# Row-by-row kernel mixing for the first two images, two of image 0's input transforms moved to GpSimd, and the semaphore counts that follow

A Trainium2 kernel in raw Bass, reviewed for correctness before it was run.

## The reference

~~~python
import numpy as np
import jax
import jax.numpy as jnp
def _softmax(x, axis=-1):
    return jax.nn.softmax(x, axis=axis)
def _gelu(x):
    return jax.nn.gelu(x, approximate=True)
def _silu(x):
    return jax.nn.silu(x)
def _sigmoid(x):
    return jax.nn.sigmoid(x)
def _layernorm(x, axis=-1, eps=1e-05):
    m = jnp.mean(x, axis=axis, keepdims=True)
    v = jnp.var(x, axis=axis, keepdims=True)
    return (x - m) / jnp.sqrt(v + eps)
def _scatter_add(tgt, idx, src, axis=0):
    return tgt.at[idx].add(src)
def _segment_sum(src, seg, n):
    return jax.ops.segment_sum(src, seg, n)
kernel_name = 'mk_conv_preact_d2_conv_nchw256_r2_5adcac'
def setup_inputs(seed: int=0):
    np.random.seed(seed)
    _w = jnp.asarray
    def _rec_inputs():
        import jax
        import jax.numpy as jnp
        _gk = jax.random.key(seed)
        x = -0.0003929 + 0.9999 * jax.random.normal(jax.random.fold_in(_gk, 1), (16, 128, 32, 32), jnp.float32)
        return x
    x = _rec_inputs()
    def _L0_conv_setup():
        import jax, jax.numpy as jnp
        import numpy as np
        from jax import lax
        BN_EPS = 1e-05
        key = jax.random.key(seed)
        ks = jax.random.split(key, 4)
        B, C1, H, W = (16, 128, 32, 32)
        E, C2, K = (4, 128, 3)
        x = jax.random.normal(ks[0], (B, C1, H, W), dtype=jnp.float32)
        w_route = jax.random.normal(ks[1], (E, C1), dtype=jnp.float32) * 0.02
        b_route = jnp.zeros((E,), dtype=jnp.float32)
        w_experts = jax.random.normal(ks[2], (E, C2, C1, K, K), dtype=jnp.float32) * 0.02
        bn_gamma = jnp.ones((C2,), dtype=jnp.float32)
        bn_beta = jnp.zeros((C2,), dtype=jnp.float32)
        bn_mean = jnp.zeros((C2,), dtype=jnp.float32)
        bn_var = jnp.ones((C2,), dtype=jnp.float32)
        return {'x': x, 'w_route': w_route, 'b_route': b_route, 'w_experts': w_experts, 'bn_gamma': bn_gamma, 'bn_beta': bn_beta, 'bn_mean': bn_mean, 'bn_var': bn_var}
    _L0_conv_all = _L0_conv_setup()
    _L0_conv_in = {k: v for k, v in _L0_conv_all.items() if k in ('w_route', 'b_route', 'w_experts', 'bn_gamma', 'bn_beta', 'bn_mean', 'bn_var')}
    del _L0_conv_all
    def _L1_conv_setup():
        import jax, jax.numpy as jnp
        import numpy as np
        key = jax.random.key(seed)
        kx, kw = jax.random.split(key)
        x = jax.random.normal(kx, (32, 128, 56, 56), dtype=jnp.float32)
        W = jax.random.normal(kw, (128, 128, 3, 3), dtype=jnp.float32)
        return {'x': x, 'W': W}
    _L1_conv_all = _L1_conv_setup()
    _L1_conv_in = {k: v for k, v in _L1_conv_all.items() if k in ('W',)}
    del _L1_conv_all
    return {'x': x, 'L0_conv_w_route': _L0_conv_in['w_route'], 'L0_conv_b_route': _L0_conv_in['b_route'], 'L0_conv_w_experts': _L0_conv_in['w_experts'], 'L0_conv_bn_gamma': _L0_conv_in['bn_gamma'], 'L0_conv_bn_beta': _L0_conv_in['bn_beta'], 'L0_conv_bn_mean': _L0_conv_in['bn_mean'], 'L0_conv_bn_var': _L0_conv_in['bn_var'], 'L1_conv_W': _L1_conv_in['W']}
def reference(x, L0_conv_w_route, L0_conv_b_route, L0_conv_w_experts, L0_conv_bn_gamma, L0_conv_bn_beta, L0_conv_bn_mean, L0_conv_bn_var, L1_conv_W):
    import jax
    import jax.numpy as jnp
    def _L0_conv_ref(x, w_route, b_route, w_experts, bn_gamma, bn_beta, bn_mean, bn_var):
        import jax, jax.numpy as jnp
        import numpy as np
        from jax import lax
        BN_EPS = 1e-05
        pooled = jnp.mean(x, axis=(2, 3))
        routing = jax.nn.sigmoid(pooled @ w_route.T + b_route)
        E, Co, Ci, kh, kw = w_experts.shape
        w = w_experts.reshape(E * Co, Ci, kh, kw)
        pad = kh // 2
        y = lax.conv_general_dilated(x, w, window_strides=(1, 1), padding=[(pad, pad), (pad, pad)], dimension_numbers=('NCHW', 'OIHW', 'NCHW'))
        B, _, Ho, Wo = y.shape
        y = y.reshape(B, E, Co, Ho, Wo)
        out = jnp.einsum('beohw,be->bohw', y, routing)
        inv = bn_gamma / jnp.sqrt(bn_var + BN_EPS)
        out = out * inv[None, :, None, None] + (bn_beta - bn_mean * inv)[None, :, None, None]
        return jax.nn.silu(out)
    def _L1_conv_ref(x, W):
        import jax, jax.numpy as jnp
        import numpy as np
        Wb = jnp.sign(W)
        out = jax.lax.conv_general_dilated(x, Wb, window_strides=(1, 1), padding=((1, 1), (1, 1)), rhs_dilation=(1, 1), dimension_numbers=('NCHW', 'OIHW', 'NCHW'), feature_group_count=1)
        return out
    def _gn(v, G=32, eps=1e-05):
        B_, C_, H_, W_ = v.shape
        g = v.reshape(B_, G, C_ // G, H_, W_)
        m = jnp.mean(g, axis=(2, 3, 4), keepdims=True)
        s = jnp.var(g, axis=(2, 3, 4), keepdims=True)
        return ((g - m) / jnp.sqrt(s + eps)).reshape(v.shape)
    def _ln_c(v, eps=1e-06):
        m = jnp.mean(v, axis=1, keepdims=True)
        s = jnp.var(v, axis=1, keepdims=True)
        return (v - m) / jnp.sqrt(s + eps)
    def _ln_t(v, eps=1e-05):
        m = jnp.mean(v, axis=-1, keepdims=True)
        s = jnp.var(v, axis=-1, keepdims=True)
        return (v - m) / jnp.sqrt(s + eps)
    def _to_tokens(v):
        B_, C_, H_, W_ = v.shape
        return v.reshape(B_, C_, H_ * W_).transpose(0, 2, 1)
    def _from_tokens(t, like):
        B_, C_, H_, W_ = like.shape
        return t.transpose(0, 2, 1).reshape(B_, C_, H_, W_)
    x = x + _L0_conv_ref(_gn(x), L0_conv_w_route, L0_conv_b_route, L0_conv_w_experts, L0_conv_bn_gamma, L0_conv_bn_beta, L0_conv_bn_mean, L0_conv_bn_var)
    x = x + _L1_conv_ref(_gn(x), L1_conv_W)
    return x
_drawn_inputs = setup_inputs
def setup_inputs(seed=0):
    import zlib
    import numpy as np
    out = dict(_drawn_inputs(seed))
    spreads = {'L0_conv_b_route': (0.0, 0.381),
     'L0_conv_bn_gamma': (1.0, 0.2),
     'L0_conv_bn_beta': (0.0, 0.1),
     'L0_conv_bn_mean': (0.0, 0.1),
     'L0_conv_bn_var': (1.0, 0.2)}
    factors = {'L0_conv_w_route': 52.774}
    for name, (base, spread) in spreads.items():
        noise = np.random.default_rng([zlib.crc32(name.encode()), seed]).standard_normal(out[name].shape)
        drawn = base * np.exp(spread * noise) if base else spread * noise
        out[name] = jnp.asarray(drawn.astype(out[name].dtype))
    for name, factor in factors.items():
        out[name] = (out[name] * factor).astype(out[name].dtype)
    return out
~~~

## The kernel before

This version passed the check below.

~~~python
from contextlib import ExitStack
import numpy as np
import concourse.bass as bass
from concourse import mybir
F32 = mybir.dt.float32
F16 = mybir.dt.float16
ALU = mybir.AluOpType
ACT = mybir.ActivationFunctionType
AX_X = mybir.AxisListType.X
B, C, H, W = 16, 128, 32, 32
E, K = 4, 3
HW = H * W
GROUPS = 32
GSIZE = C // GROUPS
PH, PW = H + 2, W + 2
TILES = H // 2
NU = 4
KCO = K * C
BANK = 512
GN_EPS = 1e-5
BN_EPS = 1e-5
ACT_SCALE = 256.0
MORDER = (1, 2, 0, 3)
MIX_PARTS = ((slice(1, 2), slice(2, 3), slice(0, NU, 3)), (slice(1, 2), slice(2, 3), slice(0, NU, 3)))
MIX_PART_OF = (0, 1, 2, 2)
IN, MID = 0, 1
SQ = 32
SG = SQ // GSIZE
WARM = (6, 14)
P_GAMMA, P_BETA, P_MEAN, P_VAR, P_WROUTE, P_BROUTE, P_COLS = 0, 1, 2, 3, 4, 8, 12
def build(nc, x, w_experts, w_sign, params, out):
    x_v = x.rearrange("b c h w -> b c (h w)")
    out_v = out.rearrange("b c h w -> b c (h w)")
    we_v = w_experts.rearrange("p k e x o -> p k e (x o)")
    ws_v = w_sign.rearrange("p y x o -> p (y x o)")
    with ExitStack() as ctx:
        def sb(name, shape, dt=F32):
            return ctx.enter_context(nc.sbuf_tensor(name, shape, dt))
        def psum(name, shape):
            return ctx.enter_context(nc.psum_tensor(name, shape, F32))
        def sem(name):
            return ctx.enter_context(nc.semaphore(name))
        X = sb("X", [C, B * HW])
        UE = sb("UE", [C, E, NU, KCO])
        g1 = sb("g1", [C, E, KCO])
        gsum = sb("gsum", [C, E, KCO])
        U = [sb(f"U{p}", [C, NU, KCO]) for p in range(2)]
        xn = sb("xn", [C, PH, PW])
        V = [sb(f"V{p}", [C, NU, TILES, PW]) for p in range(2)]
        m1s = sb("m1s", [C, BANK])
        m12 = sb("m12", [C, 2, BANK])
        y = sb("y", [C, H, W])
        hn = sb("hn", [C, HW])
        hi = [sb(f"hi{p}", [C, PH, PW], F16) for p in range(2)]
        lo = [sb(f"lo{p}", [C, PH, PW], F16) for p in range(2)]
        ws_raw = sb("ws_raw", [C, K * KCO])
        ws_pos = sb("ws_pos", [C, K * KCO], F16)
        ws_neg = sb("ws_neg", [C, K * KCO], F16)
        ws = sb("ws", [C, K * KCO], F16)
        prm = sb("prm", [C, P_COLS])
        ones = sb("ones", [C, C])
        nhalf = sb("nhalf", [C, 2])
        bn_ve = sb("bn_ve", [C, 1])
        bn_rs = sb("bn_rs", [C, 1])
        bn_scale = sb("bn_scale", [C, 1])
        bn_mscale = sb("bn_mscale", [C, 1])
        bn_shift = sb("bn_shift", [C, 1])
        stat = sb("stat", [C, 2 * SQ])
        nmean = sb("nmean", [C, 2])
        statT = sb("statT", [C, 2 * SQ])
        gsumT = sb("gsumT", [C, SG])
        dev2T = sb("dev2T", [C, SQ])
        spreadT = sb("spreadT", [C, SQ])
        gspreadT = sb("gspreadT", [C, SG])
        normT = sb("normT", [C, 3 * SQ])
        norm = sb("norm", [C, 3 * SQ])
        rstd = sb("rstd", [C, 2])
        gbias = sb("gbias", [C, 2])
        mean, var = stat[:, 0:2], stat[:, SQ:SQ + 2]
        ve, ngmean, dev_in = norm[:, 0:2], norm[:, SQ:SQ + 2], norm[:, 2 * SQ + IN:2 * SQ + IN + 1]
        contrib = sb("contrib", [C, E])
        pooled = sb("pooled", [C, E])
        bshare = sb("bshare", [C, E])
        wroute = sb("wroute", [C, E])
        junk = sb("junk", [C, HW])
        th = sb("th", [C, E])
        warm_out = sb("warm_out", [C, 1])
        hsum = sb("hsum", [C, 1])
        route = [sb(f"route{p}", [C, E]) for p in range(2)]
        pm = [psum(f"pm{k}", [C, BANK]) for k in range(NU)]
        pc = psum("pc", [C, 2, BANK])
        ps_route = psum("ps_route", [C, BANK])
        ps_warm = psum("ps_warm", [C, BANK])
        ps_logits = ps_route[:, 0:E]
        x_loaded = [sem("x_loaded0"), sem("x_loaded1")]
        we_loaded = [sem(f"we_loaded{e}") for e in range(E)]
        ws_loaded = sem("ws_loaded")
        prm_loaded = sem("prm_loaded")
        stored = sem("stored")
        zeroed = sem("zeroed")
        bn_ve_ready = sem("bn_ve_ready")
        bn_rs_ready = sem("bn_rs_ready")
        bn_ready = sem("bn_ready")
        g1_halved = sem("g1_halved")
        gsum_ready = sem("gsum_ready")
        ue_ready = sem("ue_ready")
        ws_ready = sem("ws_ready")
        mean_in_ready = sem("mean_in_ready")
        mean_mid_ready = sem("mean_mid_ready")
        nmean_in_ready = sem("nmean_in_ready")
        nmean_mid_ready = sem("nmean_mid_ready")
        var_in_ready = sem("var_in_ready")
        var_mid_ready = sem("var_mid_ready")
        statT_ready = sem("statT_ready")
        gsumT_ready = sem("gsumT_ready")
        dev2T_ready = sem("dev2T_ready")
        spreadT_ready = sem("spreadT_ready")
        gspreadT_ready = sem("gspreadT_ready")
        normT_ready = sem("normT_ready")
        norm_ready = sem("norm_ready")
        rstd_ready = sem("rstd_ready")
        gbias_ready = sem("gbias_ready")
        contrib_ready = sem("contrib_ready")
        pooled_ready = sem("pooled_ready")
        plogits_ready = sem("plogits_ready")
        route_prm_ready = sem("route_prm_ready")
        tanh_ready = sem("tanh_ready")
        route_ready = sem("route_ready")
        xn_ready = sem("xn_ready")
        v_ready = sem("v_ready")
        mix_first = sem("mix_first")
        mixed = sem("mixed")
        m_ready = sem("m_ready")
        m1_copied = sem("m1_copied")
        m12_ready = sem("m12_ready")
        y_ready = sem("y_ready")
        silu_ready = sem("silu_ready")
        h_ready = sem("h_ready")
        hn_ready = sem("hn_ready")
        hi_ready = sem("hi_ready")
        lo_ready = sem("lo_ready")
        conv_ready = sem("conv_ready")
        out_ready = sem("out_ready")
        def img(i):
            return X[:, bass.ts(i, HW)]
        def has(i):
            return not isinstance(i, int) or 0 <= i < B
        def wait(eng, s, n):
            if not isinstance(n, int) or n > 0:
                eng.wait_ge(s, n)
        def at(i, n):
            return isinstance(i, int) and i == n
        def apart(eng):
            eng.wait_ge(prm_loaded, 16)
        def chained(t):
            return has(t + 2) or has(t)
        def parts_before(i):
            if isinstance(i, int):
                return sum(len(MIX_PARTS[j]) if j < len(MIX_PARTS) else 1 for j in range(i))
            return i + sum(len(parts) - 1 for parts in MIX_PARTS)
        def mixed_by(i):
            return (E - 1) * parts_before(i + 1)
        def pipeline(eng, step):
            lo_t, hi_t = 2, B - 2
            for t in range(-2, lo_t):
                step(t, t % 2)
            with eng.Fori(lo_t, hi_t - 1, 2) as t:
                step(t, 0)
                step(t + 1, 1)
            for t in range(hi_t, B + 2):
                step(t, t % 2)
        block = ctx.enter_context(nc.Block())
        @block.sync
        def _(sp):
            def load(i, p):
                sp.dma_start(img(i), x_v[i, :, :]).then_inc(x_loaded[p], 16)
            load(0, 0)
            sp.dma_start(prm[:], params).then_inc(prm_loaded, 16)
            for e in range(E):
                sp.dma_start(UE[:, e, 0, :], we_v[:, 0, e, :]).then_inc(we_loaded[e], 16)
                sp.dma_start(UE[:, e, NU - 1, :], we_v[:, 2, e, :]).then_inc(we_loaded[e], 16)
                sp.dma_start(g1[:, e, :], we_v[:, 1, e, :]).then_inc(we_loaded[e], 16)
            load(1, 1)
            sp.dma_start(ws_raw[:], ws_v).then_inc(ws_loaded, 16)
            with sp.Fori(2, B - 1, 2) as i:
                for p in range(2):
                    sp.wait_ge(x_loaded[p], i * 8)
                    load(i + p, p)
            with sp.Fori(0, B - 1) as i:
                sp.wait_ge(out_ready, i + 1)
                sp.dma_start(out_v[i, :, :], img(i)).then_inc(stored, 16)
            for half in range(2):
                sp.wait_ge(out_ready, B + half)
                cols = slice(half * BANK, (half + 1) * BANK)
                sp.dma_start(out_v[B - 1, :, cols], img(B - 1)[:, cols]).then_inc(stored, 16)
            sp.wait_ge(stored, 16 * (B + 1))
        @block.gpsimd
        def _(pool):
            nc.gpsimd.memset(nhalf[:], -0.5).then_inc(zeroed, 1)
            nc.gpsimd.memset(ones[:], 1.0).then_inc(zeroed, 1)
            for buf in (xn, *hi, *lo):
                nc.gpsimd.memset(buf[:, 0:PH:PH - 1, :], 0.0).then_inc(zeroed, 1)
                nc.gpsimd.memset(buf[:, 1:PH - 1, 0:PW:PW - 1], 0.0).then_inc(zeroed, 1)
            nc.gpsimd.memset(stat[:], 0.0).then_inc(zeroed, 1)
            for p in range(2):
                nc.gpsimd.memset(V[p][:].rearrange("p k t w -> p (k t) w")[:, :, 0:PW:PW - 1], 0.0).then_inc(zeroed, 1)
            pool.wait_ge(zeroed, 1)
            pool.wait_ge(bn_ve_ready, 1)
            nc.gpsimd.tensor_tensor(bn_rs[:], bn_ve[:], nhalf[:, 0:1], ALU.pow).then_inc(bn_rs_ready, 1)
            def expert(e):
                pool.wait_ge(we_loaded[e], 48)
                nc.gpsimd.tensor_tensor(gsum[:, e, :], UE[:, e, 0, :], UE[:, e, NU - 1, :], ALU.add) \
                  .then_inc(gsum_ready, 1)
            def sign_weights():
                pool.wait_ge(ws_loaded, 16)
                nc.gpsimd.tensor_scalar(ws_pos[:], ws_raw[:], 0.0, None, ALU.is_gt).then_inc(ws_ready, 1)
                nc.gpsimd.tensor_scalar(ws_neg[:], ws_raw[:], 0.0, None, ALU.is_lt).then_inc(ws_ready, 1)
                pool.wait_ge(ws_ready, 2)
                nc.gpsimd.tensor_tensor(ws[:], ws_pos[:], ws_neg[:], ALU.subtract).then_inc(ws_ready, 1)
            def step(t, p):
                if at(t, -2):
                    expert(0)
                    expert(1)
                if at(t, -1):
                    expert(2)
                    expert(3)
                if at(t, 0):
                    sign_weights()
                if chained(t):
                    pool.wait_ge(norm_ready, t + 3)
                    nc.gpsimd.tensor_tensor(rstd[:], ve, nhalf[:], ALU.pow).then_inc(rstd_ready, 1)
            pipeline(pool, step)
        @block.tensor
        def _(pe):
            def warm(products):
                for n in range(products):
                    nc.tensor.matmul(ps_warm[:, 0:C], ones[:], ones[:], start=True, stop=True)
            def route_logits(i):
                if has(i):
                    pe.wait_ge(pooled_ready, i + 1)
                    nc.tensor.matmul(ps_logits, ones[:], pooled[:], start=True, stop=True) \
                      .then_inc(plogits_ready, 1)
            def condconv_row(t, p, n):
                if not has(t):
                    return
                k = MORDER[n]
                pe.wait_ge(v_ready, NU * t + n + 1)
                if isinstance(t, int) and t < len(MIX_PARTS):
                    pe.wait_ge(mixed, (E - 1) * (parts_before(t) + MIX_PART_OF[n] + 1))
                elif n == 0:
                    pe.wait_ge(mixed, mixed_by(t))
                if k == 1:
                    wait(pe, m1_copied, t)
                elif k == 2:
                    wait(pe, m12_ready, 2 * t)
                else:
                    wait(pe, y_ready, 2 * t - (1 if k == 0 else 0))
                for kx in range(K):
                    mm = nc.tensor.matmul(pm[k][:], U[p][:, k, kx * C:(kx + 1) * C],
                                          V[p][:, k, :, kx:kx + W], start=(kx == 0), stop=(kx == K - 1))
                mm.then_inc(m_ready, 1)
            def sign_conv(i, p, n):
                part, half, tap = n // (2 * K * K), n // (K * K) % 2, n % (K * K)
                ky, kx = tap // K, tap % K
                if n == 0:
                    pe.wait_ge(hi_ready, i + 1)
                    wait(pe, out_ready, i)
                if n == 2 * K * K:
                    pe.wait_ge(lo_ready, i + 1)
                r = half * (H // 2) + ky
                mm = nc.tensor.matmul(pc[:, half, :], ws[:, tap * C:(tap + 1) * C],
                                      (hi, lo)[part][p][:, r:r + H // 2, kx:kx + W],
                                      start=(part == 0 and tap == 0), stop=(part == 1 and tap == K * K - 1))
                if part == 1 and tap == K * K - 1:
                    mm.then_inc(conv_ready, 1)
            def step(t, p):
                if at(t, -2) or at(t, -1):
                    if at(t, -1):
                        warm(WARM[0])
                    route_logits(t + 1)
                    if at(t, -1):
                        warm(WARM[1])
                    return
                for n in range(NU):
                    condconv_row(t, p, n)
                    if n == (1 if at(t, 0) else 0):
                        route_logits(t + 1)
                if at(t, 1):
                    pe.wait_ge(ws_ready, 3)
                if has(t - 1):
                    for n in range(4 * K * K):
                        sign_conv(t - 1, 1 - p, n)
            pe.wait_ge(zeroed, 2)
            pe.wait_ge(prm_loaded, 16)
            pipeline(pe, step)
        @block.scalar
        def _(act):
            def stats_in(i, p):
                if has(i):
                    apart(act)
                    act.wait_ge(x_loaded[p], 16 * (i // 2 + 1) if isinstance(i, int) else 8 * (i - p) + 16)
                    wait(act, statT_ready, i)
                    nc.scalar.activation(junk[:], img(i), ACT.Identity, scale=1.0 / HW,
                                         accum_out=mean[:, IN:IN + 1]).then_inc(mean_in_ready, 1)
                    act.wait_ge(mean_in_ready, i + 1)
                    channel_var(i, IN, nmean_in_ready, var_in_ready)
            def stats_mid(i):
                if has(i):
                    act.wait_ge(mean_mid_ready, i + 1)
                    act.wait_ge(statT_ready, i + 2)
                    channel_var(i, MID, nmean_mid_ready, var_mid_ready)
            def channel_var(i, col, nmean_ready, var_ready):
                c = slice(col, col + 1)
                nc.scalar.activation(nmean[:, c], mean[:, c], ACT.Copy, scale=-HW ** -0.5).then_inc(nmean_ready, 1)
                apart(act)
                act.wait_ge(nmean_ready, i + 1)
                nc.scalar.activation(junk[:], img(i), ACT.Square, bias=nmean[:, c], scale=HW ** -0.5,
                                     accum_out=var[:, c]).then_inc(var_ready, 1)
            def normalise(i):
                if has(i):
                    apart(act)
                    act.wait_ge(gbias_ready, i + 1)
                    nc.scalar.activation(xn[:, 1:1 + H, 1:1 + W],
                                         img(i).rearrange("p (h w) -> p h w", h=H), ACT.Identity,
                                         bias=gbias[:, IN:IN + 1], scale=rstd[:, IN:IN + 1]).then_inc(xn_ready, 1)
            def routing(i, p):
                if has(i):
                    act.wait_ge(plogits_ready, i + 1)
                    nc.scalar.activation(th[:], ps_logits, ACT.Tanh, scale=0.5).then_inc(tanh_ready, 1)
                    act.wait_ge(tanh_ready, i + 1)
                    if not isinstance(i, int) or i >= 2:
                        act.wait_ge(mixed, mixed_by(i - 2))
                    nc.scalar.activation(route[p][:], th[:], ACT.Copy, bias=0.5, scale=0.5).then_inc(route_ready, 1)
            def mix(i, p):
                if has(i):
                    act.wait_ge(route_ready, i + 1)
                    if at(i, 0):
                        act.wait_ge(ue_ready, 2)
                        for rows in MIX_PARTS[0]:
                            nc.scalar.activation(U[p][:, rows, :], UE[:, 0, rows, :], ACT.Copy,
                                                 scale=route[p][:, 0:1]).then_inc(mix_first, 1)
                        return
                    wait(act, m_ready, NU * (i - 1))
                    nc.scalar.activation(U[p][:].rearrange("p k n -> p (k n)"),
                                         UE[:, 0, :, :].rearrange("p k n -> p (k n)"), ACT.Copy,
                                         scale=route[p][:, 0:1]).then_inc(mix_first, 1)
            def split(i, p):
                if has(i):
                    apart(act)
                    act.wait_ge(gbias_ready, i + 3)
                    nc.scalar.activation(hi[p][:, 1:1 + H, 1:1 + W],
                                         img(i).rearrange("p (h w) -> p h w", h=H), ACT.Identity,
                                         bias=gbias[:, MID:MID + 1], scale=rstd[:, MID:MID + 1]).then_inc(hi_ready, 1)
                    nc.scalar.activation(hn[:], img(i), ACT.Identity, bias=gbias[:, MID:MID + 1],
                                         scale=rstd[:, MID:MID + 1]).then_inc(hn_ready, 1)
            def halve_g1(e):
                act.wait_ge(we_loaded[e], 48)
                nc.scalar.mul(g1[:, e, :], g1[:, e, :], 0.5).then_inc(g1_halved, 1)
            def copy_m1(i):
                if has(i):
                    act.wait_ge(m_ready, NU * i + 1)
                    wait(act, m12_ready, 2 * i)
                    nc.scalar.copy(m1s[:], pm[1][:]).then_inc(m1_copied, 1)
            def silu(i):
                if has(i):
                    act.wait_ge(y_ready, 2 * i + 2)
                    nc.scalar.activation(y[:], y[:], ACT.Silu, bias=bn_shift[:, 0:1],
                                         scale=bn_scale[:, 0:1]).then_inc(silu_ready, 1)
            def step(t, p):
                if at(t, -1):
                    for e in range(E - 1):
                        halve_g1(e)
                if at(t, 0):
                    copy_m1(t)
                normalise(t + 1)
                if at(t, -1):
                    halve_g1(E - 1)
                routing(t + 1, 1 - p)
                mix(t + 1, 1 - p)
                if not at(t, 0):
                    copy_m1(t)
                split(t - 1, 1 - p)
                stats_in(t + 2, p)
                if at(t, 0):
                    act.wait_ge(bn_ready, 4)
                silu(t)
                stats_mid(t)
            act.wait_ge(zeroed, 1)
            nc.scalar.activation(warm_out[:], nhalf[:, 0:1], ACT.Silu)
            act.wait_ge(zeroed, 15)
            pipeline(act, step)
        @block.vector
        def _(dve):
            v = nc.vector
            def chain_start(t):
                if not chained(t):
                    return
                n = t + 3
                groups = lambda ap: ap.rearrange("p (g k) -> p g k", k=GSIZE)
                spread_out = lambda ap: ap[:].unsqueeze(2).to_broadcast([C, SG, GSIZE])
                devT = normT[:, 2 * SQ:3 * SQ]
                if has(t + 2):
                    dve.wait_ge(var_in_ready, t + 3)
                if has(t):
                    dve.wait_ge(mean_mid_ready, t + 1)
                    dve.wait_ge(var_mid_ready, t + 1)
                v.transpose(statT[:], stat[:]).then_inc(statT_ready, 1)
                dve.wait_ge(statT_ready, n)
                v.tensor_reduce(gsumT[:], groups(statT[:, 0:SQ]), AX_X, ALU.add).then_inc(gsumT_ready, 1)
                dve.wait_ge(gsumT_ready, n)
                v.scalar_tensor_tensor(out=groups(devT), in0=spread_out(gsumT), scalar=-1.0 / GSIZE,
                                       in1=groups(statT[:, 0:SQ]), op0=ALU.mult, op1=ALU.add) \
                 .then_inc(normT_ready, 1)
                v.tensor_scalar(groups(normT[:, SQ:2 * SQ]), spread_out(gsumT), -1.0 / GSIZE, None, ALU.mult) \
                 .then_inc(normT_ready, 1)
                dve.wait_ge(normT_ready, 3 * n - 2)
                v.tensor_tensor(dev2T[:], devT, devT, ALU.mult).then_inc(dev2T_ready, 1)
                dve.wait_ge(dev2T_ready, n)
                v.tensor_tensor(spreadT[:], dev2T[:], statT[:, SQ:2 * SQ], ALU.add).then_inc(spreadT_ready, 1)
                dve.wait_ge(spreadT_ready, n)
                v.tensor_reduce(gspreadT[:], groups(spreadT[:]), AX_X, ALU.add).then_inc(gspreadT_ready, 1)
                dve.wait_ge(gspreadT_ready, n)
                v.tensor_scalar(groups(normT[:, 0:SQ]), spread_out(gspreadT), 1.0 / (GSIZE * ACT_SCALE ** 2),
                                GN_EPS / ACT_SCALE ** 2, ALU.mult, ALU.add).then_inc(normT_ready, 1)
                dve.wait_ge(normT_ready, 3 * n)
                v.transpose(norm[:], normT[:]).then_inc(norm_ready, 1)
            def chain_end(t):
                if not chained(t):
                    return
                dve.wait_ge(rstd_ready, t + 3)
                v.tensor_tensor(gbias[:], ngmean, rstd[:], ALU.mult).then_inc(gbias_ready, 1)
                if has(t + 2):
                    v.tensor_scalar(contrib[:], wroute[:], dev_in, rstd[:, IN:IN + 1], ALU.mult, ALU.mult) \
                     .then_inc(contrib_ready, 1)
                    dve.wait_ge(contrib_ready, t + 3)
                    v.tensor_tensor(pooled[:], contrib[:], bshare[:], ALU.add).then_inc(pooled_ready, 1)
            def expert(e, k):
                if k == 1:
                    dve.wait_ge(gsum_ready, e + 1)
                    dve.wait_ge(g1_halved, e + 1)
                v.scalar_tensor_tensor(out=UE[:, e, k, :], in0=gsum[:, e, :], scalar=0.5, in1=g1[:, e, :],
                                       op0=ALU.mult, op1=ALU.add if k == 1 else ALU.subtract).then_inc(ue_ready, 1)
            def transform(i, p, k):
                if not has(i):
                    return
                if k == MORDER[0]:
                    dve.wait_ge(xn_ready, i + 1)
                    wait(dve, m_ready, NU * (i - 1))
                a, b, op = ((0, 2, ALU.subtract), (1, 2, ALU.add), (2, 1, ALU.subtract), (1, 3, ALU.subtract))[k]
                v.tensor_tensor(V[p][:, k, :, 1:1 + W], xn[:, a:a + H - 1:2, 1:1 + W],
                                xn[:, b:b + H - 1:2, 1:1 + W], op).then_inc(v_ready, 1)
            def mix_part(i, n):
                rows = MIX_PARTS[i][n]
                dve.wait_ge(mix_first, n + 1 if i == 0 else len(MIX_PARTS[0]) + i)
                dve.wait_ge(ue_ready, 2 * E - (1 if i == 0 and n == 0 else 0))
                for e in range(1, E):
                    if e > 1:
                        dve.wait_ge(mixed, (E - 1) * (parts_before(i) + n) + e - 1)
                    v.scalar_tensor_tensor(out=U[i][:, rows, :], in0=UE[:, e, rows, :], scalar=route[i][:, e:e + 1],
                                           in1=U[i][:, rows, :], op0=ALU.mult, op1=ALU.add).then_inc(mixed, 1)
            def mix(i, p, e):
                if has(i):
                    if e == 1:
                        dve.wait_ge(mix_first, i + len(MIX_PARTS[0]))
                    else:
                        dve.wait_ge(mixed, mixed_by(i) - E + e)
                    u = U[p][:].rearrange("p k n -> p (k n)")
                    v.scalar_tensor_tensor(out=u, in0=UE[:, e, :, :].rearrange("p k n -> p (k n)"),
                                           scalar=route[p][:, e:e + 1], in1=u, op0=ALU.mult, op1=ALU.add) \
                     .then_inc(mixed, 1)
            def low_part(i, p):
                if has(i):
                    dve.wait_ge(hn_ready, i + 1)
                    dve.wait_ge(hi_ready, i + 1)
                    wait(dve, conv_ready, 2 * i - 2)
                    v.tensor_tensor(lo[p][:, 1:1 + H, 1:1 + W], hn[:].rearrange("p (h w) -> p h w", h=H),
                                    hi[p][:, 1:1 + H, 1:1 + W], ALU.subtract).then_inc(lo_ready, 1)
            def inverse(i, part):
                if not has(i):
                    return
                rows = y[:].rearrange("p (t two) w -> p two t w", two=2)
                view = lambda ap: ap.rearrange("p (t w) -> p t w", t=TILES)
                if part == 0:
                    dve.wait_ge(m1_copied, i + 1)
                    dve.wait_ge(m_ready, NU * i + 2)
                    wait(dve, y_ready, 2 * i)
                    v.tensor_tensor(m12[:, 0, :], m1s[:], pm[2][:], ALU.add).then_inc(m12_ready, 1)
                    v.tensor_tensor(m12[:, 1, :], m1s[:], pm[2][:], ALU.subtract).then_inc(m12_ready, 1)
                elif part == 1:
                    dve.wait_ge(m12_ready, 2 * i + 1)
                    dve.wait_ge(m_ready, NU * i + 3)
                    v.tensor_tensor(rows[:, 0, :, :], view(m12[:, 0, :]), view(pm[0][:]), ALU.add).then_inc(y_ready, 1)
                else:
                    dve.wait_ge(m12_ready, 2 * i + 2)
                    dve.wait_ge(m_ready, NU * i + 4)
                    v.tensor_tensor(rows[:, 1, :, :], view(m12[:, 1, :]), view(pm[3][:]), ALU.subtract) \
                     .then_inc(y_ready, 1)
            def residual(i):
                if has(i):
                    dve.wait_ge(silu_ready, i + 1)
                    v.scalar_tensor_tensor(out=img(i), in0=y[:].rearrange("p h w -> p (h w)"), scalar=1.0, in1=img(i),
                                           op0=ALU.mult, op1=ALU.add, accum_out=hsum[:]).then_inc(h_ready, 1)
                    dve.wait_ge(h_ready, i + 1)
                    v.tensor_scalar(mean[:, MID:MID + 1], hsum[:], 1.0 / HW, None, ALU.mult).then_inc(mean_mid_ready, 1)
            def output(i):
                if has(i):
                    dve.wait_ge(conv_ready, 2 * i + 2)
                    v.scalar_tensor_tensor(out=img(i), in0=pc[:].rearrange("p a n -> p (a n)"),
                                           scalar=1.0 / ACT_SCALE, in1=img(i), op0=ALU.mult, op1=ALU.add) \
                     .then_inc(out_ready, 1)
            def output_last():
                for half in range(2):
                    dve.wait_ge(conv_ready, 2 * B - 1 + half)
                    part = img(B - 1)[:, half * BANK:(half + 1) * BANK]
                    v.scalar_tensor_tensor(out=part, in0=pc[:, half, :], scalar=1.0 / ACT_SCALE, in1=part,
                                           op0=ALU.mult, op1=ALU.add).then_inc(out_ready, 1)
            def step(t, p):
                if at(t, B + 1):
                    output_last()
                    return
                if at(t, -2):
                    chain_start(t)
                    for k in (1, 2):
                        expert(0, k)
                elif at(t, -1):
                    first_kernels()
                elif at(t, 0):
                    first_image()
                else:
                    if at(t, B):
                        chain_end(t - 1)
                        output(t - 2)
                    else:
                        output(t - 2)
                        chain_end(t - 1)
                    for k in MORDER:
                        transform(t + 1, 1 - p, k)
                    mix(t + 1, 1 - p, 1)
                    inverse(t, 0)
                    inverse(t, 1)
                    mix(t + 1, 1 - p, 2)
                    inverse(t, 2)
                    low_part(t - 1, 1 - p)
                    residual(t)
                    mix(t + 1, 1 - p, 3)
                    chain_start(t)
            def first_kernels():
                chain_end(-2)
                for k in (1, 2):
                    expert(1, k)
                transform(0, 0, 1)
                for k in (1, 2):
                    expert(2, k)
                expert(3, 1)
                mix_part(0, 0)
                transform(0, 0, 2)
                expert(3, 2)
                mix_part(0, 1)
                chain_start(-1)
                transform(0, 0, 0)
                transform(0, 0, 3)
                chain_end(-1)
                mix_part(0, 2)
            def first_image():
                transform(1, 1, 1)
                transform(1, 1, 2)
                mix_part(1, 0)
                mix_part(1, 1)
                inverse(0, 0)
                inverse(0, 1)
                inverse(0, 2)
                transform(1, 1, 0)
                transform(1, 1, 3)
                residual(0)
                mix_part(1, 2)
                chain_start(0)
            dve.wait_ge(prm_loaded, 16)
            v.tensor_scalar(bn_ve[:], prm[:, P_VAR:P_VAR + 1], BN_EPS, None, ALU.add).then_inc(bn_ve_ready, 1)
            v.tensor_scalar(bshare[:], prm[:, P_BROUTE:P_BROUTE + E], 1.0 / C, None, ALU.mult) \
             .then_inc(route_prm_ready, 1)
            v.tensor_scalar(wroute[:], prm[:, P_WROUTE:P_WROUTE + E], 1.0 / ACT_SCALE, None, ALU.mult) \
             .then_inc(route_prm_ready, 1)
            dve.wait_ge(bn_rs_ready, 1)
            v.tensor_tensor(bn_scale[:], bn_rs[:], prm[:, P_GAMMA:P_GAMMA + 1], ALU.mult).then_inc(bn_ready, 1)
            dve.wait_ge(bn_ready, 1)
            v.tensor_tensor(bn_mscale[:], bn_scale[:], prm[:, P_MEAN:P_MEAN + 1], ALU.mult).then_inc(bn_ready, 1)
            dve.wait_ge(bn_ready, 2)
            v.tensor_tensor(bn_shift[:], prm[:, P_BETA:P_BETA + 1], bn_mscale[:], ALU.subtract).then_inc(bn_ready, 1)
            v.tensor_scalar(bn_scale[:], bn_scale[:], 1.0 / ACT_SCALE, None, ALU.mult).then_inc(bn_ready, 1)
            dve.wait_ge(route_prm_ready, 2)
            dve.wait_ge(zeroed, 15)
            pipeline(dve, step)
def kernel(x, L0_conv_w_route, L0_conv_b_route, L0_conv_w_experts, L0_conv_bn_gamma, L0_conv_bn_beta,
           L0_conv_bn_mean, L0_conv_bn_var, L1_conv_W):
    import concourse.bacc as bacc
    from concourse.bass_utils import run_bass_kernel_spmd
    lay = np.ascontiguousarray
    bn = [np.asarray(a)[:, None] for a in (L0_conv_bn_gamma, L0_conv_bn_beta, L0_conv_bn_mean, L0_conv_bn_var)]
    params = bn + [np.asarray(L0_conv_w_route).T, np.broadcast_to(np.asarray(L0_conv_b_route)[None, :], (C, E))]
    arrays = {
        "x": lay(x),
        "w_experts": lay(np.transpose(np.asarray(L0_conv_w_experts), (2, 3, 0, 4, 1))),
        "w_sign": lay(np.transpose(np.asarray(L1_conv_W), (1, 2, 3, 0))),
        "params": lay(np.concatenate(params, axis=1)),
    }
    nc = bacc.Bacc("TRN2", target_bir_lowering=False, num_devices=1)
    args = [nc.dram_tensor(n, a.shape, mybir.dt.from_np(a.dtype), kind="ExternalInput").ap() for n, a in arrays.items()]
    out = nc.dram_tensor("out", (B, C, H, W), F32, kind="ExternalOutput").ap()
    build(nc, *args, out)
    r = run_bass_kernel_spmd(nc, [arrays], core_ids=[0])
    return r.results[0]["out"]
~~~

## The change

The change shortens the start of the pipeline. Images 0 and 1 now mix their routed kernels one Winograd row at a time in `MORDER`, so TensorE can start each row as soon as that row is mixed. For image 0, the transforms of rows 0 and 3 move from VectorE to GpSimd, and a new semaphore `v_pool_ready` announces them. `parts_before`, the `v_ready` targets and the `mix_first` targets are rebased to the new counts, and TensorE gets a longer warm-up.

~~~diff
--- before.py
+++ after.py
@@ -20,14 +20,13 @@
 GN_EPS = 1e-5
 BN_EPS = 1e-5
 ACT_SCALE = 256.0
 MORDER = (1, 2, 0, 3)
-MIX_PARTS = ((slice(1, 2), slice(2, 3), slice(0, NU, 3)), (slice(1, 2), slice(2, 3), slice(0, NU, 3)))
-MIX_PART_OF = (0, 1, 2, 2)
+ROWWISE = 2
 IN, MID = 0, 1
 SQ = 32
 SG = SQ // GSIZE
-WARM = (6, 14)
+WARM = (14, 14)
 P_GAMMA, P_BETA, P_MEAN, P_VAR, P_WROUTE, P_BROUTE, P_COLS = 0, 1, 2, 3, 4, 8, 12
 def build(nc, x, w_experts, w_sign, params, out):
     x_v = x.rearrange("b c h w -> b c (h w)")
     out_v = out.rearrange("b c h w -> b c (h w)")
@@ -126,8 +125,9 @@
         route_prm_ready = sem("route_prm_ready")
         tanh_ready = sem("tanh_ready")
         route_ready = sem("route_ready")
         xn_ready = sem("xn_ready")
+        v_pool_ready = sem("v_pool_ready")
         v_ready = sem("v_ready")
         mix_first = sem("mix_first")
         mixed = sem("mixed")
         m_ready = sem("m_ready")
@@ -154,11 +154,11 @@
             eng.wait_ge(prm_loaded, 16)
         def chained(t):
             return has(t + 2) or has(t)
         def parts_before(i):
-            if isinstance(i, int):
-                return sum(len(MIX_PARTS[j]) if j < len(MIX_PARTS) else 1 for j in range(i))
-            return i + sum(len(parts) - 1 for parts in MIX_PARTS)
+            if isinstance(i, int) and i < ROWWISE:
+                return NU * i
+            return NU * ROWWISE + i - ROWWISE
         def mixed_by(i):
             return (E - 1) * parts_before(i + 1)
         def pipeline(eng, step):
             lo_t, hi_t = 2, B - 2
@@ -210,8 +210,13 @@
             def expert(e):
                 pool.wait_ge(we_loaded[e], 48)
                 nc.gpsimd.tensor_tensor(gsum[:, e, :], UE[:, e, 0, :], UE[:, e, NU - 1, :], ALU.add) \
                   .then_inc(gsum_ready, 1)
+            def first_transform(k):
+                pool.wait_ge(xn_ready, 1)
+                a, b = ((0, 2), None, None, (1, 3))[k]
+                nc.gpsimd.tensor_tensor(V[0][:, k, :, 1:1 + W], xn[:, a:a + H - 1:2, 1:1 + W],
+                                        xn[:, b:b + H - 1:2, 1:1 + W], ALU.subtract).then_inc(v_pool_ready, 1)
             def sign_weights():
                 pool.wait_ge(ws_loaded, 16)
                 nc.gpsimd.tensor_scalar(ws_pos[:], ws_raw[:], 0.0, None, ALU.is_gt).then_inc(ws_ready, 1)
                 nc.gpsimd.tensor_scalar(ws_neg[:], ws_raw[:], 0.0, None, ALU.is_lt).then_inc(ws_ready, 1)
@@ -223,8 +228,10 @@
                     expert(1)
                 if at(t, -1):
                     expert(2)
                     expert(3)
+                    first_transform(0)
+                    first_transform(3)
                 if at(t, 0):
                     sign_weights()
                 if chained(t):
                     pool.wait_ge(norm_ready, t + 3)
@@ -243,11 +250,14 @@
             def condconv_row(t, p, n):
                 if not has(t):
                     return
                 k = MORDER[n]
-                pe.wait_ge(v_ready, NU * t + n + 1)
-                if isinstance(t, int) and t < len(MIX_PARTS):
-                    pe.wait_ge(mixed, (E - 1) * (parts_before(t) + MIX_PART_OF[n] + 1))
+                if at(t, 0) and k in (0, 3):
+                    pe.wait_ge(v_pool_ready, 1 if k == 0 else 2)
+                else:
+                    pe.wait_ge(v_ready, NU * t + n + 1 - (0 if at(t, 0) else 2))
+                if isinstance(t, int) and t < ROWWISE:
+                    pe.wait_ge(mixed, (E - 1) * (parts_before(t) + n + 1))
                 elif n == 0:
                     pe.wait_ge(mixed, mixed_by(t))
                 if k == 1:
                     wait(pe, m1_copied, t)
@@ -335,10 +345,10 @@
                 if has(i):
                     act.wait_ge(route_ready, i + 1)
                     if at(i, 0):
                         act.wait_ge(ue_ready, 2)
-                        for rows in MIX_PARTS[0]:
-                            nc.scalar.activation(U[p][:, rows, :], UE[:, 0, rows, :], ACT.Copy,
+                        for k in MORDER:
+                            nc.scalar.activation(U[p][:, k, :], UE[:, 0, k, :], ACT.Copy,
                                                  scale=route[p][:, 0:1]).then_inc(mix_first, 1)
                         return
                     wait(act, m_ready, NU * (i - 1))
                     nc.scalar.activation(U[p][:].rearrange("p k n -> p (k n)"),
@@ -448,21 +458,22 @@
                     wait(dve, m_ready, NU * (i - 1))
                 a, b, op = ((0, 2, ALU.subtract), (1, 2, ALU.add), (2, 1, ALU.subtract), (1, 3, ALU.subtract))[k]
                 v.tensor_tensor(V[p][:, k, :, 1:1 + W], xn[:, a:a + H - 1:2, 1:1 + W],
                                 xn[:, b:b + H - 1:2, 1:1 + W], op).then_inc(v_ready, 1)
-            def mix_part(i, n):
-                rows = MIX_PARTS[i][n]
-                dve.wait_ge(mix_first, n + 1 if i == 0 else len(MIX_PARTS[0]) + i)
-                dve.wait_ge(ue_ready, 2 * E - (1 if i == 0 and n == 0 else 0))
+            def mix_row(i, n):
+                k = MORDER[n]
+                dve.wait_ge(mix_first, n + 1 if i == 0 else NU + i)
+                if i == 0:
+                    dve.wait_ge(ue_ready, 2 * E if n > 0 else 2 * E - 1)
                 for e in range(1, E):
                     if e > 1:
                         dve.wait_ge(mixed, (E - 1) * (parts_before(i) + n) + e - 1)
-                    v.scalar_tensor_tensor(out=U[i][:, rows, :], in0=UE[:, e, rows, :], scalar=route[i][:, e:e + 1],
-                                           in1=U[i][:, rows, :], op0=ALU.mult, op1=ALU.add).then_inc(mixed, 1)
+                    v.scalar_tensor_tensor(out=U[i][:, k, :], in0=UE[:, e, k, :], scalar=route[i][:, e:e + 1],
+                                           in1=U[i][:, k, :], op0=ALU.mult, op1=ALU.add).then_inc(mixed, 1)
             def mix(i, p, e):
                 if has(i):
                     if e == 1:
-                        dve.wait_ge(mix_first, i + len(MIX_PARTS[0]))
+                        dve.wait_ge(mix_first, NU + i)
                     else:
                         dve.wait_ge(mixed, mixed_by(i) - E + e)
                     u = U[p][:].rearrange("p k n -> p (k n)")
                     v.scalar_tensor_tensor(out=u, in0=UE[:, e, :, :].rearrange("p k n -> p (k n)"),
@@ -551,29 +562,30 @@
                 transform(0, 0, 1)
                 for k in (1, 2):
                     expert(2, k)
                 expert(3, 1)
-                mix_part(0, 0)
+                mix_row(0, 0)
                 transform(0, 0, 2)
                 expert(3, 2)
-                mix_part(0, 1)
+                mix_row(0, 1)
                 chain_start(-1)
-                transform(0, 0, 0)
-                transform(0, 0, 3)
+                mix_row(0, 2)
+                dve.wait_ge(v_pool_ready, 2)
                 chain_end(-1)
-                mix_part(0, 2)
+                mix_row(0, 3)
             def first_image():
                 transform(1, 1, 1)
                 transform(1, 1, 2)
-                mix_part(1, 0)
-                mix_part(1, 1)
+                mix_row(1, 0)
+                mix_row(1, 1)
                 inverse(0, 0)
                 inverse(0, 1)
                 inverse(0, 2)
                 transform(1, 1, 0)
+                mix_row(1, 2)
+                residual(0)
                 transform(1, 1, 3)
-                residual(0)
-                mix_part(1, 2)
+                mix_row(1, 3)
                 chain_start(0)
             dve.wait_ge(prm_loaded, 16)
             v.tensor_scalar(bn_ve[:], prm[:, P_VAR:P_VAR + 1], BN_EPS, None, ALU.add).then_inc(bn_ve_ready, 1)
             v.tensor_scalar(bshare[:], prm[:, P_BROUTE:P_BROUTE + E], 1.0 / C, None, ALU.mult) \
~~~

## The check

The check is the build for the chip, then a run in the instruction-level simulator with its race detector on. The run must end, and the outputs must be finite and agree with the reference within bounds. The ways it can end:

A. it passes
B. a data race: two accesses to the same memory (SBUF, PSUM or DRAM) that nothing orders, a PSUM bank conflict among them
C. a semaphore race: a wait that different increments can meet, or an increment or clear that is not ordered with a wait and can change what the wait sees
D. deadlock or hang: instructions wait on each other for ever, whether the build finds the cycle, the simulator stops, or the run times out
E. NaN or inf turns up in an output or on the way
F. wrong values: finite, but they differ from the reference by more than the check allows
G. a read of memory that was never written or still holds another tile's data, or an access out of bounds
H. the build refuses the kernel: no space, an operand or instruction that the hardware rules do not allow, or a check of the builder such as low-precision accumulation
I. the chip stops the program with an error

## The review, before the run

**xn, the riskiest buffer.** ACT's `normalise` writes it and GpSimd now reads it in `first_transform`.
- The read is behind `pool.wait_ge(xn_ready, 1)`. The border zeros are covered too, because ACT passed `act.wait_ge(zeroed, 15)` before it raised `xn_ready`. There are 2 + 10 + 1 + 2 = 15 memsets.
- `normalise(1)` overwrites xn after `gbias_ready` reaches 2, which `chain_end(-1)` raises. DVE runs `dve.wait_ge(v_pool_ready, 2)` just before that call, so both GpSimd reads have finished. GpSimd's second `rstd_ready` increment also follows them in program order.
- For image 1, `transform(1, 1, 3)` now comes after `residual(0)`. The next writer, `normalise(2)`, needs `chain_end(0)` in DVE's step 1, which is later still.

**V[0].** GpSimd writes rows 0 and 3; DVE writes rows 1 and 2.
- PE waits for `v_pool_ready` 1 for k=0 and 2 for k=3, matching the issue order.
- Image 2 reuses V[0] behind `m_ready` ≥ 4, after PE has read every row of image 0.
- The slices 0:31:2, 2:33:2, 1:32:2 and 3:34:2 each give 16 rows, inside PH = 34. The operand pairs and the subtraction equal DVE's table.
- All operands are SBUF fp32, so the Trainium skill's rule that GpSimd cannot touch PSUM (PSUM page) is kept.

**v_ready.** Image 0 now gives 2 increments and every later image gives 4.
- Image 0 waits for 1 and 2. Image 1 waits for 4+n+1−2, that is 3 to 6.
- Image 15's last wait is 62, and the total is 2+15·4 = 62.

**mixed.** Images 0 and 1 give 12 each; later images give 3 each.
- `parts_before` is 0, 4, 8, 9 for 0 to 3, and i+6 for a loop variable, whose smallest argument is 2.
- PE waits for 3, 6, 9, 12 and then 15, 18, 21, 24. Image 2 gets 27.
- In `mix(2)`, e=2 waits for 25 and e=3 for 26, as they should.
- The last wait is 3·22 = 66, and the total is 24+14·3 = 66.
- `routing(2)` waits for 12, so route[0] is free.

**mix_first.** ACT gives 4, then 1 per image. `mix_row(0, n)` waits for n+1, image 1 for 5, image 2 for 6 and image 15 for 19. All match.

**U and UE.**
- ACT and DVE touch a row in turn, behind `mix_first`. DVE's dependent steps are separated by `mixed`, which answers the skill's warning that a same-engine VectorE read-after-write needs a semaphore.
- `mix_row(0, 0)` needs `ue_ready` 7, and the seventh increment is `expert(3, 1)`. Later rows of image 0 need 8.
- Image 1 drops that wait, but DVE has already passed 8 itself.
- Rows 0 and 3 of UE come by DMA; `gsum_ready` 4 covers them transitively.

**Deadlock.**
- DVE's new wait needs GpSimd's two transforms. They need `xn_ready` 1, then `gbias_ready` 1, then `chain_end(-2)`, then `rstd_ready` 1. All of these come earlier.
- GpSimd's `expert(2)` and `expert(3)` precede the transforms, so DVE's `expert` calls are not held.
- PE waits for `pooled_ready` 2 between rows 1 and 2. `chain_end(-1)` supplies it without needing PE rows 0 or 3.
- `mix_row(0, 3)` precedes `inverse(0, 2)`, which needs `m_ready` 4.
- `residual(0)` needs `silu(0)`, whose own wait, `y_ready` 2, needs DVE inverses already issued.

**Other.** `WARM` adds matmuls into `ps_warm`, which nothing reads. PSUM banks are handled as before. No use of `MIX_PARTS` or `MIX_PART_OF` remains. The numerics do not change, since these are the same fp32 operations in the same order per element.

**Least trust.** `NU + i` and `NU * ROWWISE + i - ROWWISE` put an integer on the left of a loop variable in a sum. The passing version shows only `i + constant` and integer-times-variable. Since `NU * t` works, the reflected sum very probably works too. After that comes the xn handoff across three engines, which closes on both sides.

Chances: A 91%, B 3%, C 1%, D 2%, E 0.5%, F 1%, G 0.5%, H 1%, I 0%.

Forecast: A

## The result

The version passed the check.

## Why

The run shows that the version passes. It does not isolate any one wait, since no variant with a line left out is shown. The account below comes from counting the code.

**xn, now touched by three engines.** ACT writes it in `normalise`, and DVE and GpSimd read it.
- GpSimd's reads of image 0 stand behind `pool.wait_ge(xn_ready, 1)`.
- The overwrite by `normalise(1)` waits for `gbias_ready` 2. `chain_end(-1)` raises that, and DVE runs `dve.wait_ge(v_pool_ready, 2)` just before it.
- GpSimd also issues its second `rstd` after both transforms, in program order. Whether the race detector would accept that order alone, without the DVE wait, is not run.

**Placement on GpSimd.** The transforms run in trip t = -2+1 = -1, after `expert(3)` and before that trip's `rstd` instruction.
- Their `xn_ready` 1 needs `gbias_ready` 1, hence `rstd_ready` 1, which GpSimd issued in trip -2.
- Had they been put under `at(t, -2)`, they would stand ahead of that first `rstd` in GpSimd's code order. GpSimd would wait on `xn_ready` while the holder, its own `rstd`, came later: a deadlock (not run).

**V[0].** PE waits for `v_pool_ready` 1 for k = 0 and 2 for k = 3, the order of `first_transform(0)` and `first_transform(3)`. If those two calls were swapped, `v_pool_ready` 1 alone would no longer show that row 0 was written (not run). For image 2, DVE rewrites V[0] after `m_ready` 4, and it has already waited for `v_pool_ready` 2.

**v_ready.** Image 0 gives 2 increments and the other 15 images give 4 each, so the total is 62. The last wait is 4·15+3+1−2 = 62. Without the `2` in `- (0 if at(t, 0) else 2)`, image 15 would wait for 63 at n = 2, which never arrives: a hang at the last image (not run).

**mixed.** Each row-wise image gives 4·3 = 12 and each later image 3, so the total is 24+14·3 = 66.
- `parts_before(16)` is 8+16−2 = 22, and 3·22 = 66.
- Inside the loop the argument is never below 2, so the `NU * ROWWISE + i - ROWWISE` branch is the right one there.
- A stale constant here could hang PE or release it while `U` was still being mixed (not run).

**mix_first.** ACT gives 4 and then 1 per image. `mix_row(0, n)` waits for n+1 and the rest wait for `NU + i`, ending at 19.

**UE and U.**
- `mix_row(0, 0)` waits for `ue_ready` 7, raised by `expert(3, 1)`. Row 2 of expert 3 comes with the eighth, and the later rows of image 0 wait for 8.
- Dropping the wait for image 1 is safe because DVE passed 8 in `mix_row(0, 1)`.
- ACT's read of expert 0's DMA-loaded rows is ordered by its own `act.wait_ge(we_loaded[e], 48)` in `halve_g1(0)`.

**The split of image 1.** `transform(1, 1, 3)` moved behind `residual(0)`, but `normalise(2)` needs `chain_end(0)`, which DVE issues only in the next step.

**Not settled.** A pass does not show how close any access comes to a race, nor whether the start is faster. That the reflected sums on a loop variable build is now shown by the run.

## On a chip

The pass says nothing of timing on a chip. The Trainium skill's SBUF page says a VectorE instruction with two SBUF inputs contends with a GpSimd instruction that reads SBUF, so the transforms moved to GpSimd may hold up VectorE work, or be held up by it, during start-up. Whether the longer `WARM` helps is shown by nothing here.

## The review in hindsight

The forecast was right. The deciding steps were the totals carried to the last image (62 against 62, 66 against 66, 19 against 19) and the search for a later writer of xn. The latter found `dve.wait_ge(v_pool_ready, 2)` ahead of `chain_end(-1)`, and `chain_end(0)` behind the moved `transform(1, 1, 3)`.

Two points were thinner than they could have been. "Rows 0 and 3 of UE come by DMA; `gsum_ready` 4 covers them transitively" accounts for DVE's reads, but ACT's read of expert 0 in `mix` is ordered by ACT's own wait in `halve_g1`. "PE waits for `pooled_ready` 2 between rows 1 and 2" means the positions n = 1 and n = 2, which in `MORDER` are rows 2 and 0. Neither changes the outcome.

The doubt about an integer on the left of a loop variable was fair, since the earlier version shows no such sum. The run closes it.

## What to carry to other kernels

When work for one trip moves to another engine, recount every semaphore it used to raise, and carry each sum to the last trip: an offset that is wrong by a constant can go unnoticed until the end. Then take each buffer the moved work reads, find its next writer, and name the wait that puts the new reader first. Check also that the moved instruction does not stand ahead of something on its new engine that its own input depends on.
